# Graph network layer with normalised edge messages, node sums and residual norm

A Trainium2 kernel in Tile, and a series of changes to it. Each change is traced through the code, then its result is given.

The fast path projects node features on TensorE, splits the results into three bf16 parts and keeps those for the edge windows in DRAM tables. It walks the 100000 edges in 196 pieces of up to four 128-edge tiles: `edge_hot` builds one-hot rows, `edges` accumulates edge and node products in PSUM, and `evict` copies them to `hs_all`. The generator `places` ranks every edge within its source block and writes row numbers to `place_i`, which the indirect DMAs of `scatters` use to sort message rows into `sorted_d`. Those rows are read back by pairs of blocks, normalised, summed per node and finished with the residual norm. Code order of the accesses to each tile gives the semaphores and slot releases; generators advanced by `run` interleave the stages, and `general_path` is a second implementation in plain chunk loops.

## The inputs

The reference program's inputs, by name, type and shape:

~~~text
x: float32 [6250, 128]
src: int32 [100000]
dst: int32 [100000]
edge_attr_128: float32 [100000, 128]
L0_gnn_W: float32 [384, 128]
L0_gnn_b: float32 [128]
L0_gnn_gamma: float32 [128]
L0_gnn_beta: float32 [128]
~~~

## The kernel

This version passes the check below. Parts that the changes do not touch are left out, as marked.

~~~python
from contextlib import ExitStack
import concourse.bass as bass
import concourse.tile as tile
from concourse import mybir
from concourse._compat import with_exitstack
from concourse.masks import make_identity
F32 = mybir.dt.float32
BF16 = mybir.dt.bfloat16
F16 = mybir.dt.float16
I32 = mybir.dt.int32
AF = mybir.ActivationFunctionType
ALU = mybir.AluOpType
AX = mybir.AxisListType
P = 128
D = 128
LN_EPS = 1e-5
N = 6250
E = 100000
TILES = 782
LAST = E - (TILES - 1) * P
NB, BN = 50, 125
RUN = 8
NPAD = 6400
PT = 4
WN = 42
TABLES = [(0, 512), (0, 1536), (0, NPAD)]
PIECES = 196
TABLE_FROM = [0, 13, 45, PIECES]
HALF = PIECES // 2
BANKS = {"hp": 2, "sel": 3, "tr": 1}
SPLITS = [(168, 4, 320, [8, 12, 24, 44, 44, 36]),
# ... lines 32 to 37 left out
EARLY = 19
TMAX = 44
BY_PE = 4
DIRECT = 2
FIRST = 20
FN = 4
PG = 7
PG_AT = 192
XG = 4
ROW = 132
ACW = 130
MAGIC = 12582912.0
BIG = 1.0e4
TINY = 1.0e-12
# ... lines 52 to 57 left out
def dram_ap(t, offset, ap):
    return bass.AP(tensor=t.tensor, offset=t.offset + offset, ap=ap)
def col_bc(t, n):
    return t.unsqueeze(2).to_broadcast([t.shape[0], t.shape[1], n])
def row_bc(t, n):
    return t.unsqueeze(1).to_broadcast([t.shape[0], n, t.shape[1]])
def flat(t):
    return t.rearrange("p t d -> p (t d)")
def fast_path(ctx, tc, io, bad_d, found):
    nc = tc.nc
    first_tile = first_tiles()
    const = ctx.enter_context(tc.tile_pool(name="const", bufs=1))
    dram = ctx.enter_context(tc.tile_pool(name="dram", bufs=1, space=bass.MemoryType.DRAM))
    psum = ctx.enter_context(tc.tile_pool(name="psum", bufs=1, space=bass.MemoryType.PSUM))
    xb_d = [dram.tile([3, hi - lo, D], BF16, name=f"xb_d{k}") for k, (lo, hi) in enumerate(TABLES)]
    written = mybir.DependencyInfo(mybir.DependencyClass.Sync, mybir.DependencyReason.DATA)
    done = []
    def pe(i, cost=1):
        done.append((i.ins, cost))
        return i
    drel_d = dram.tile([PIECES, PT * P], BF16, name="drel_d")
    sorted_d = [dram.tile([NB * k * P + n * P, ROW], F32, name=f"sorted{s}")
                for s, (n, k, _, _) in enumerate(SPLITS)]
    tabs = ctx.enter_context(tc.tile_pool(name="tabs", bufs=1))
    place_pool = ctx.enter_context(tc.tile_pool(name="place", bufs=1))
    edge = ctx.enter_context(tc.tile_pool(name="edge", bufs=2))
    early = ExitStack()
    setup = early.enter_context(tc.tile_pool(name="setup", bufs=1))
    proj_pool = early.enter_context(tc.tile_pool(name="proj", bufs=2))
    xT_of = {}
    def load_x(g, k):
        xT = proj_pool.tile([P, XG * P], F32, name="xT", bufs=3)
        n = min(XG * P, (NPAD, TABLES[1][1])[k] - g * XG * P)
        nc.sync.dma_start(xT[:, :n], io[("xT", "xN")[k]][:, g * XG * P:g * XG * P + n])
        xT_of[g, k] = xT
    n0 = FIRST
    b_bc = const.tile([P, D], F32, name="b_bc")
    gamma_bc = const.tile([P, D], F32, name="gamma_bc")
    beta_bc = const.tile([P, D], F32, name="beta_bc")
    w3 = const.tile([P, 3, D], F32, name="w3")
    w_in = io["W"].rearrange("(k p) d -> p k d", p=P)
    src_i = setup.tile([P, TILES], I32, name="src_i")
    dst_i = setup.tile([HALF, 2, PT * P], I32, name="dst_i")
    base_i = setup.tile([1, PIECES], I32, name="base_i")
    dst0_i = setup.tile([1, BY_PE, PT * P], I32, name="dst0_i")
    DG = 2
    held = {}
    def edge_feats(q):
        t0 = q * PT
        g = min(DG, PIECES - q)
        eT = edge.tile([P, DG * PT * P], F32, name="eT", bufs=3)
# ... lines 109 to 112 left out
    eps = const.tile([P, 1], F32, name="eps")
# ... lines 114 to 117 left out
    gamma_r = const.tile([1, D], F32, name="gamma_r")
    x0 = setup.tile([P, P], F32, name="x0")
# ... lines 120 to 124 left out
    warm = const.tile([P, 1], F32, name="warm")
# ... lines 126 to 141 left out
    iota_i = const.tile([P, P], I32, name="iota_i")
    nc.gpsimd.iota(iota_i, pattern=[[1, P]], base=0, channel_multiplier=0)
    part_i = const.tile([P, 1], I32, name="part_i")
    nc.gpsimd.iota(part_i, pattern=[[1, 1]], base=0, channel_multiplier=1)
    ident = const.tile([P, P], F32, name="ident")
    make_identity(nc, ident)
    spare_i = setup.tile([P, TMAX], I32, name="spare_i")
    nc.gpsimd.iota(spare_i, pattern=[[P, TMAX]], base=0, channel_multiplier=1)
    ones_h = const.tile([P, P], BF16, name="ones_h")
    nc.vector.memset(ones_h, 1.0)
    iota_row = const.tile([P, P], F32, name="iota_row")
    beside_t = psum.tile([P, 512], F32, name="beside")
    beside, counts = beside_t[:, :PG_AT], beside_t[:, PG_AT:]
    iota_p, zero_p, at = beside[:, 0:P], beside[:, P:P + 1], beside[:, P + 8:P + 8 + NB]
    part = const.tile([P, 1], F32, name="part")
    before = const.tile([P, P], BF16, name="before")
    ident_h = const.tile([P, P], BF16, name="ident_h")
    ident_f16 = const.tile([P, P], F16, name="ident_f16")
    twice_f16 = const.tile([P, P], F16, name="twice_f16")
    minus_f16 = const.tile([P, P], F16, name="minus_f16")
    minus_h = const.tile([P, P], BF16, name="minus_h")
    spare = const.tile([P, TMAX], F32, name="spare")
    part_w = const.tile([P, 1], F32, name="part_w")
    over_w = const.tile([P, 2], F32, name="over_w")
    def constants():
# ... lines 167 to 171 left out
        nc.vector.tensor_scalar(minus_h, ident, -1.0, None, op0=ALU.mult)
    def more_constants():
        nc.vector.tensor_copy(ident_h, ident)
        nc.vector.tensor_copy(ident_f16, ident)
        nc.vector.tensor_scalar(over_w[:, 0:1], part, WN - 0.5, float(WN), op0=ALU.is_gt,
                                op1=ALU.mult)
        nc.vector.tensor_scalar(over_w[:, 1:2], part, 2 * WN - 0.5, float(WN), op0=ALU.is_gt,
                                op1=ALU.mult)
        nc.vector.tensor_tensor(part_w, part, over_w[:, 0:1], op=ALU.subtract)
        nc.vector.tensor_tensor(part_w, part_w, over_w[:, 1:2], op=ALU.subtract)
    def late_constants():
        nc.vector.tensor_scalar(minus_f16, ident, -1.0, None, op0=ALU.mult)
        nc.vector.tensor_scalar(twice_f16, ident, 2.0, None, op0=ALU.mult)
    empty = const.tile([P, RUN, ROW], F32, name="empty")
    none = const.tile([P, 2], F32, name="none")
    nc.vector.memset(none[:, 0:1], 0.0)
    nc.vector.memset(none[:, 1:2], 200.0)
    def clean():
        nc.scalar.copy(flat(empty), none[:, 0:1].to_broadcast([P, RUN * ROW]))
        nc.scalar.copy(empty[:, :, D], none[:, 1:2].to_broadcast([P, RUN]))
# ... lines 192 to 198 left out
    sgn = const.tile([P, D], F32, name="sgn")
    wsum = const.tile([P, 4], F32, name="wsum")
    wmean = const.tile([P, 4], F32, name="wmean")
    w = const.tile([P, 3, D], F32, name="w")
    bias = const.tile([P, D], F32, name="bias")
    sgn_r = const.tile([1, D], BF16, name="sgn_r")
    def signs():
# ... lines 206 to 208 left out
        spread = psum.tile([P, 512], F32, name="pa")[:, :D]
        nc.tensor.matmul(spread, ones_h[0:1, :], sgn_r, start=True, stop=True)
        nc.scalar.copy(sgn, spread)
    def weights(j0, j1):
        nc.vector.tensor_reduce(wsum[:, j0:j1], w3[:, j0:j1, :], axis=AX.X, op=ALU.add)
        nc.vector.tensor_scalar(wmean[:, j0:j1], wsum[:, j0:j1], 1.0 / D, None, op0=ALU.mult)
# ... lines 215 to 217 left out
    def weight_sums(j):
        junk = setup.tile([P, D], F32, name=f"junk{j}")
        nc.scalar.activation(junk, w3[:, j, :], AF.Identity, accum_out=wsum[:, j:j + 1])
# ... lines 221 to 225 left out
    xb0 = setup.tile([P, 3, D], BF16, name="xb0")
    def first_rows():
        ps = psum.tile([P, XG, P], F32, name="tr", bufs=BANKS["tr"])[:, 0, :]
        nc.tensor.matmul(ps, x0, w[:, 1, :], start=True, stop=True, skip_group_check=True)
        yield
        for i in range(3):
            nc.scalar.copy(xb0[:, i, :], ps)
            if i < 2:
                yield
                nc.tensor.matmul(ps, minus_h, xb0[:, i, :], start=False, stop=True,
                                 skip_group_check=True)
        yield
# ... lines 238 to 242 left out
    bkt = const.tile([P, TILES], F32, name="bkt")
    bkt_h = const.tile([P, TILES], BF16, name="bkt_h")
    sloc = const.tile([P, TILES], F32, name="sloc")
    src_f = setup.tile([P, TILES], F32, name="src_f")
    def source_blocks(t0, t1, part=None):
        c = slice(t0, t1)
        if part != 1:
# ... lines 250 to 252 left out
    def source_rows(c):
# ... lines 254 to 259 left out
        nc.vector.tensor_copy(bkt_h[:, c], bkt[:, c])
    def source_places(t0, t1, c):
        nc.vector.tensor_scalar(src_f[:, c], bkt[:, c], 0.5, -0.25, op0=ALU.mult, op1=ALU.add)
        nc.vector.tensor_scalar(src_f[:, c], src_f[:, c], MAGIC, None, op0=ALU.add)
# ... lines 264 to 273 left out
    bad = const.tile([P, 8], F32, name="bad")
    nc.vector.memset(bad, 0.0)
    ones_f = const.tile([P, 1], F32, name="ones_f")
    nc.vector.memset(ones_f, 1.0)
    drel = setup.tile([HALF, 2, PT * P], BF16, name="drel")
    minus0 = setup.tile([HALF, 2], F32, name="minus0")
    drel0 = setup.tile([1, BY_PE, PT * P], BF16, name="drel0")
    minus00 = setup.tile([1, BY_PE], F32, name="minus00")
    def first_windows(h0, h1):
        for h in range(h0, h1):
            if h < DIRECT:
                nc.scalar.copy(drel0[:, h, :], dst0_i[:, h, :])
                continue
            if h == DIRECT:
                nc.scalar.mul(minus00, dst0_i[:, :, 0], -1.0)
            nc.scalar.activation(drel0[:, h, :], dst0_i[:, h, :], AF.Identity,
                                 bias=minus00[:, h:h + 1])
    def windows():
        nc.scalar.mul(minus0, dst_i[:, :, 0], -1.0)
        for h in range(2):
            nc.scalar.activation(drel[:, h, :], dst_i[:, h, :], AF.Identity,
                                 bias=minus0[:, h:h + 1])
        nc.scalar.dma_start(drel_d.rearrange("(p h) e -> p (h e)", h=2), flat(drel))
    def check_windows():
        ends = setup.tile([HALF, 2, 2], F32, name="ends")
        nc.vector.tensor_reduce(ends[:, :, 0], dst_i, axis=AX.X, op=ALU.min)
        nc.vector.tensor_reduce(ends[:, :, 1], dst_i, axis=AX.X, op=ALU.max)
        nc.vector.tensor_scalar(bad[0:1, 6:6 + DIRECT], ends[0:1, 0:DIRECT, 1], P - 0.5, None,
                                op0=ALU.is_gt)
        for h in range(2):
            nc.vector.tensor_scalar(ends[:, h, :], ends[:, h, :], minus0[:, h:h + 1], None,
                                    op0=ALU.add)
        nc.vector.tensor_scalar(ends[:, :, 0], ends[:, :, 0], 0.0, None, op0=ALU.is_lt)
        nc.vector.tensor_scalar(ends[:, :, 1], ends[:, :, 1], WN - 0.5, None, op0=ALU.is_gt)
        for h in range(2):
            nc.vector.tensor_tensor(bad[:HALF, h:h + 1], ends[:, h, 0:1], ends[:, h, 1:2],
                                    op=ALU.add)
    base_f = setup.tile([1, PIECES], F32, name="base_f")
    base_t = setup.tile([1, PIECES], F32, name="base_t")
    base_c = const.tile([1, PIECES], I32, name="base_c")
    pieces_of = list(zip(TABLE_FROM, TABLE_FROM[1:]))
    def bases(k):
        if 0 in k:
            nc.vector.tensor_copy(base_f, base_i)
        for i in k:
            (q0, q1), (lo, hi) = pieces_of[i], TABLES[i]
            nc.vector.tensor_scalar(base_t[:, q0:q1], base_f[:, q0:q1], float(lo), float(hi - WN),
                                    op0=ALU.max, op1=ALU.min)
            nc.vector.tensor_scalar(base_c[:, q0:q1], base_t[:, q0:q1], -float(lo), None,
                                    op0=ALU.add)
    def check_bases():
        nc.vector.tensor_tensor(base_t, base_t, base_f, op=ALU.not_equal)
        nc.vector.tensor_reduce(bad[0:1, 3:4], base_t.unsqueeze(1), axis=AX.X, op=ALU.add)
    xa = tabs.tile([P, NB, 3 * D], BF16, name="xa")
    acc = tabs.tile([P, NB, ACW], F32, name="acc")
    n_proj = [-(-NB // XG), TABLES[1][1] // (XG * P)]
    n_banks = 0
    def store_part(xb_t, i):
        nc.sync.dma_start(dram_ap(xb_d[0], i * TABLES[0][1] * D, [[XG * D, P], [1, XG * D]]),
                          flat(xb_t[:, i]))
    def project(g, k):
        nonlocal n_banks
        t0 = g * XG
        m = XG if k == 1 else min(XG, NB - t0)
        xT = xT_of[g, k % 2]
        name = ("sel", "sel", "tr", "sel")[n_banks % 4]
        n_banks += 1
        ps = psum.tile([P, XG, P], F32, name=name, bufs=BANKS[name])
        for j in range(m):
            nc.tensor.matmul(ps[:, j, :], xT[:, j * P:(j + 1) * P], w[:, min(k, 1), :],
                             start=j == 0, stop=j == m - 1, skip_group_check=True)
        yield
        full = ps[:, :m, :]
        if k == 0:
            o = [xa[:, t0:t0 + m, i * D:(i + 1) * D] for i in range(3)]
            nc.vector.tensor_tensor(full, full, row_bc(bias, m), op=ALU.add)
            yield
        else:
            xb_t = proj_pool.tile([P, 3, XG, D], BF16, name="xb", bufs=4)
            o = [xb_t[:, i, :m, :] for i in range(3)]
        for i in range(2):
            nc.scalar.copy(o[i], full)
            if g == 0 and k == 1:
                store_part(xb_t, i)
            yield
            nc.tensor.matmul(full, minus_h, o[i], start=False, stop=True, skip_group_check=True)
            yield
        if g == 0 and k == 1:
            nc.scalar.copy(o[2], full)
            store_part(xb_t, 2)
            yield
            nc.sync.dma_start(
                dram_ap(xb_d[1], 0, [[XG * D, P], [TABLES[1][1] * D, 3], [1, XG * D]]),
                xb_t.rearrange("p i t d -> p i (t d)"))
            return
        nc.vector.tensor_copy(o[2], full)
        yield
        if k == 1:
            n0 = g * XG * P
            for (lo, hi), t in zip(TABLES[:2], xb_d):
                if lo <= n0 < hi:
                    nc.sync.dma_start(
                        dram_ap(t, (n0 - lo) * D, [[XG * D, P], [(hi - lo) * D, 3], [1, XG * D]]),
                        xb_t.rearrange("p i t d -> p i (t d)"))
        if k == 2:
            nc.sync.dma_start(
                dram_ap(xb_d[2], t0 * D, [[NB * D, P], [NPAD * D, 3], [1, m * D]]),
                xb_t[:, :, :m, :].rearrange("p i t d -> p i (t d)"))
        yield
    room = [const.tile([P, NB], F32, name=f"room{s}") for s in range(len(SPLITS))]
    place_i = const.tile([P, TILES], I32, name="place_i")
    for r in room:
        nc.vector.memset(r, -1.0)
    def places(s, t0, T):
        cap = SPLITS[s][1] * P
        oh = place_pool.tile([P, NB, TMAX], BF16, name="oh")
        sc = place_pool.tile([P, NB, TMAX], F16, name="sc")
        far = place_pool.tile([P, NB, TMAX], F16, name="far")
# ... lines 392 to 406 left out
        end = place_pool.tile([P, NB + 1], F32, name="end")
        nc.vector.memset(end[:, 0:1], 0.0)
        nc.vector.tensor_copy(end[:, 1:], sc_v[:, :, T - 1])
        cnt = place_pool.tile([P, NB], BF16, name="cnt")
        nc.vector.tensor_tensor(cnt, end[:, 1:], end[:, :NB], op=ALU.subtract)
        yield
        ps = counts
        nc.tensor.matmul(ps[:, 0:NB], before, cnt, start=True, stop=True)
        nc.tensor.matmul(ps[:, NB:2 * NB], ones_h, cnt, start=True, stop=True)
        yield
        nc.vector.tensor_tensor(at, room[s], ps[:, 0:NB], op=ALU.add)
        nc.vector.tensor_tensor(room[s], room[s], ps[:, NB:2 * NB], op=ALU.add)
        nc.vector.tensor_tensor(at, at, end[:, :NB], op=ALU.subtract)
        for b0, b1 in parts:
            nc.vector.tensor_tensor(far_v[:, b0:b1, :], oh_v[:, b0:b1, :],
                                    col_bc(at[:, b0:b1], T), op=ALU.mult)
            if not early:
                nc.scalar.activation(flat(sc_v[:, b0:b1, :]), flat(sc_v[:, b0:b1, :]), AF.Square)
            yield
        if early:
            nc.vector.tensor_tensor(sc_v, sc_v, oh_v, op=ALU.mult)
        pos_t = place_pool.tile([P, TMAX], F32, name="pos")
# ... lines 429 to 433 left out
        else:
# ... lines 435 to 440 left out
            for k, (wt, v, back) in enumerate(terms):
                for b in range(0, NB, PG):
# ... lines 443 to 446 left out
                    nc.tensor.matmul(sums[:, skip:c1 - c0], wt, row,
                                     start=(k == 0 and b == 0),
                                     stop=(k == len(terms) - 1 and b + PG >= NB),
                                     skip_group_check=True)
            yield
            nc.vector.tensor_reduce(pos, sums[:, :PG * T].rearrange("p (g t) -> p t g", g=PG),
                                    axis=AX.X, op=ALU.add)
        place = place_pool.tile([P, TMAX], F32, name="place")
        over = place_pool.tile([P, TMAX], F32, name="over")
        if early:
            nc.vector.scalar_tensor_tensor(place[:, :T], pos, 2.0, bkt[:, t0:t0 + T],
                                           op0=ALU.mult, op1=ALU.add)
            nc.vector.tensor_scalar(over[:, :T], pos, cap - 0.5, None, op0=ALU.is_gt)
        else:
            nc.vector.scalar_tensor_tensor(place[:, :T], pos, 1.0, bkt[:, t0:t0 + T],
                                           op0=ALU.add, op1=ALU.add)
            nc.vector.tensor_scalar(over[:, :T], pos, 2.0 * cap - 2.0, None, op0=ALU.is_gt)
        other = place_pool.tile([P, TMAX], F32, name="other")
        nc.vector.scalar_tensor_tensor(other[:, :T], spare[:, :T],
                                       float(NB * cap + (t0 - first_tile[s]) * P),
                                       place[:, :T], op0=ALU.add, op1=ALU.subtract)
        nc.vector.tensor_tensor(other[:, :T], other[:, :T], over[:, :T], op=ALU.mult)
        nc.vector.tensor_tensor(place_i[:, t0:t0 + T], place[:, :T], other[:, :T], op=ALU.add)
        yield
    def check_early():
        n = place_pool.tile([P, NB], F32, name="n_edges")
        nc.vector.tensor_scalar(n, room[0], SPLITS[0][2] - 0.5, None, op0=ALU.is_gt)
        nc.vector.tensor_reduce(bad[:, 4:5], n.unsqueeze(1), axis=AX.X, op=ALU.max)
    def check_room(s):
        for s, r in [(s, room[s])]:
            _, k, f, _ = SPLITS[s]
            n = place_pool.tile([P, NB], F32, name="n_edges")
            nc.vector.tensor_scalar(n, r, 1.0, None, op0=ALU.add)
            lo = place_pool.tile([P, NB], F32, name="lo")
            nc.vector.tensor_scalar(lo, n, float(f), None, op0=ALU.is_lt)
            nc.vector.scalar_tensor_tensor(lo, n, float(k * P), lo, op0=ALU.is_gt, op1=ALU.add)
            red = place_pool.tile([P, 1], F32, name="red")
            nc.vector.tensor_reduce(red, lo.unsqueeze(1), axis=AX.X, op=ALU.max)
            nc.vector.tensor_tensor(bad[:, 2:3], bad[:, 2:3], red, op=ALU.add)
    def flags():
        found.append(nc.values_load(
            bad_d[0:1, 0:1], min_val=0, max_val=1 << 20,
            skip_runtime_bounds_check_because="a sum of small counts"))
    def all_checks():
        nc.tensor.matmul(counts[0:1, 0:8], ones_f, bad, start=True, stop=True)
        bad_n = const.tile([1, 1], F32, name="bad_n")
        nc.vector.tensor_reduce(bad_n, counts[0:1, 0:8].unsqueeze(1), axis=AX.X, op=ALU.add)
        nc.vector.tensor_copy(bad_d, bad_n)
    HS, HG = 9, 3
    hs_of = [const.tile([P, HG * PT, ROW], F32, name=f"hs{i}") for i in range(HS // HG)]
# ... lines 497 to 499 left out
    def fill(q, n):
        r, t0 = q % HS, q * PT
        m = min(n * PT, TILES - t0)
        j = r % HG * PT
        nc.scalar.copy(hs_of[r // HG][:, j:j + m, D], sloc[:, t0:t0 + m])
    def edge_loads(q):
        if q % DG or q >= PIECES:
            return
        t0 = q * PT
        g = min(DG, PIECES - q)
        if ("eT", q // DG) not in held:
            edge_feats(q)
        db = edge.tile([P, DG * PT * P], BF16, name="db", bufs=3)
        if q >= BY_PE:
            c1 = g * PT * P
            nc.sync.dma_start(
                db[:, :c1], dram_ap(drel_d, t0 * P, [[0, P], [1, c1]]))
        held[q // DG] = (held.pop(("eT", q // DG)), db)
    def edge_window(q):
        if q >= PIECES or q < DIRECT:
            return
        k = sum(q >= x for x in TABLE_FROM[1:])
        base = nc.values_load(base_c[0:1, q:q + 1], engines=[mybir.EngineType.SP],
                              min_val=0, max_val=TABLES[k][1] - TABLES[k][0] - WN,
                              skip_runtime_bounds_check_because="kept inside the table")
        win = edge.tile([P, D], BF16, name="win", bufs=6)
        i = nc.sync.dma_start(win[:3 * WN, :], xb_d[k][:, bass.ds(base, WN), :])
        held["win", q] = win
        return i
    def hot_row(q):
        db = psum.tile([P, PT * P], F32, name="sel", bufs=BANKS["sel"])
        nc.tensor.matmul(db, ones_h[0:1, :], drel0[0:1, q, :], start=True, stop=True)
        held["row", q] = db
    def edge_hot(q):
        if q >= PIECES:
            return
        m = min(PT, TILES - q * PT)
        c0 = q % DG * PT * P
        db = held[q // DG][1][:, c0:c0 + m * P]
        if q < BY_PE:
            if ("row", q) not in held:
                hot_row(q)
            db = held.pop(("row", q))
        oh = edge.tile([P, PT * P], BF16, name="ohd", bufs=3)
        nc.vector.tensor_scalar(oh[:, :m * P], db, part if q < DIRECT else part_w, None,
                                op0=ALU.is_equal)
        held["oh", q] = oh
    def edges(s, q):
        t0 = q * PT
        m = min(PT, TILES - t0)
        c0 = q % DG * PT * P
        eT = held[q // DG][0][:, c0:c0 + m * P]
        oh, win = held.pop(("oh", q)), held.pop(("win", q), None)
        hp = psum.tile([P, PT, P], F32, name="hp", bufs=2)
        for j in range(m):
            at = slice(j * P, (j + 1) * P)
            pe(nc.tensor.matmul(hp[:, j, :], eT[:, at], w[:, 2, :], start=j == 0, stop=False,
                                skip_group_check=True), 4)
        for j in range(m):
            at = slice(j * P, (j + 1) * P)
            if q < DIRECT:
                for i in range(3):
                    pe(nc.tensor.matmul(hp[:, j, :], oh[:, at], xb0[:, i, :], start=False,
                                        stop=j == m - 1 and i == 2, skip_group_check=True))
                continue
            pe(nc.tensor.matmul(hp[:, j, :], oh[:3 * WN, at], win[:3 * WN, :],
                                start=False, stop=j == m - 1, skip_group_check=True))
        held["hp", q] = hp
    def evict(s, q):
        t0 = q * PT
        m = min(PT, TILES - t0)
        hs, hp = hs_all[q % HS], held.pop(("hp", q))
        if q % HG == 0:
            fill(q, HG)
        nc.scalar.copy(hs[:, :m, 0:D], hp[:, :m, :])
        waiting.extend((s, q, j) for j in range(m))
    TIE = (12, 195)
    waiting = []
    def scatters(n, tied):
        total, seen, at = sum(c for _, c in done), 0, []
        for i, c in done:
            seen += c
            while len(at) < n and seen * n >= (len(at) + 1) * total:
                at.append(i)
        done.clear()
        for k, (s, q, j) in enumerate(waiting[:n]):
            t = q * PT + j
            parts = P if t < TILES - 1 else LAST
            i = nc.gpsimd.indirect_dma_start(
                out=sorted_d[s][:, :],
                out_offset=bass.IndirectOffsetOnAxis(ap=place_i[:parts, t:t + 1], axis=0),
                in_=hs_all[q % HS][:parts, j, :], in_offset=None,
            )
            if tied:
                tc.add_manual_dep(i.ins, at[k].name, written, reason="rows behind products")
            tc.declare_no_dep(i.ins, group=f"scatter{s}", reason="rows of different edges")
            tc.add_to_no_dep_group(f"scatter{s}", i.ins)
            if q < EARLY:
                tc.declare_no_dep(i.ins, group="clear", reason="see check_early")
                tc.add_to_no_dep_group("early", i.ins)
        del waiting[:n]
    late = {}
    def open_late():
        early.close()
        late["blk"] = ctx.enter_context(tc.tile_pool(name="blk", bufs=2))
        late["fin"] = ctx.enter_context(tc.tile_pool(name="fin", bufs=2))
        late["turn"] = 0
        late["msg"] = [late["blk"].tile([P, KMAX, ACW], F32, name=f"msg{i}", bufs=1)
# ... lines 608 to 610 left out
        for _ in range(BANKS["sel"]):
            sel = psum.tile([P, PT, P], F32, name="sel", bufs=BANKS["sel"])
            nc.tensor.matmul(flat(sel), ones_h, row_bc(ones_h, PT), start=True, stop=True)
    KMAX = 2 * max(k for _, k, _, _ in SPLITS)
    MS = 2
    cut = const.tile([P, D], F32, name="cut")
    g2 = const.tile([P, D], F32, name="g2")
    beta2 = const.tile([P, D], F32, name="beta2")
    rg = const.tile([P, D], F32, name="rg")
# ... lines 620 to 630 left out
    AB = 4
# ... lines 632 to 636 left out
    def acc_scale(i0, i1):
        if i0 == 0:
            nc.vector.memset(acc[:, :, D:ACW], 0.0)
            late["rg"] = psum.tile([P, PT, P], F32, name="sel", bufs=BANKS["sel"])[:, 0, :]
# ... lines 641 to 646 left out
    def load_pairs(s, p, n):
        k = 2 * SPLITS[s][1]
        rows = late["blk"].tile([P, KMAX, ROW], F32, name="hl", bufs=4)
# ... lines 650 to 654 left out
    class Pairs:
# ... lines 656 to 662 left out
        def block(self, j):
            return 2 * (self.p + j // self.kp) + j % 2
        def ones(self):
            blk, k = late["blk"], self.k
            self.hl = loaded.pop((self.s, self.p))
            self.ohe = blk.tile([P, KMAX, P], F32, name="ohe", bufs=4)
# ... lines 669 to 671 left out
        def turn(self):
            self.ohn = late["blk"].tile([P, KMAX, P], BF16, name="ohn", bufs=2)
            half = self.ohe.bitcast(BF16)
            for j0, m in [(0, self.k)]:
                tr = psum.tile([P, PT, P], F32, name="tr", bufs=BANKS["tr"]).bitcast(BF16)
# ... lines 677 to 680 left out
        def turned(self):
            nc.scalar.copy(self.ohn[:, :self.k, :], self.tr[:, :self.k, :])
        def seed(self, g):
            j0, m = self.groups[g]
            self.sel[g] = psum.tile([P, PT, P], F32, name="sel", bufs=BANKS["sel"])
            nc.scalar.copy(self.sel[g][:, :m, :], self.hl[:, j0:j0 + m, 0:D])
        def pick(self, g):
# ... lines 688 to 690 left out
            else:
                name = "hp" if (g + self.p * len(self.groups)) % 2 else "sel"
                sel = psum.tile([P, PT, P], F32, name=name, bufs=BANKS[name])
# ... lines 694 to 702 left out
        def square(self, g):
            blk, m = late["blk"], self.groups[g][1]
            ss = blk.tile([P, PT], F32, name="ss", bufs=4)
            sq = blk.tile([P, PT, P], F32, name="sq")
# ... lines 707 to 709 left out
            std = blk.tile([P, PT], F32, name="std", bufs=4)
            nc.scalar.activation(std[:, :m], ss[:, :m], AF.Sqrt, bias=eps, scale=1.0 / D)
            self.std[g] = std
        def root(self, g):
            m = self.groups[g][1]
            self.rstd[g] = late["blk"].tile([P, PT], F32, name="rstd", bufs=4)
# ... lines 716 to 722 left out
        def sums(self, i=0):
            k = self.kp
            pa_t = psum.tile([P, 512], F32, name="pa")
# ... lines 726 to 736 left out
    def beta_row():
        nc.vector.tensor_copy(beta_p, beta_bc)
    class Unit:
# ... lines 740 to 744 left out
        def load(self):
            self.hl = late["blk"].tile([P, KMAX, ROW], F32, name="hl", bufs=4)
# ... lines 747 to 751 left out
        def ones(self):
            k = self.k
            self.ohe = late["blk"].tile([P, KMAX, P], F32, name="ohe", bufs=4)
# ... lines 755 to 757 left out
        def turn(self):
            self.ohn = late["blk"].tile([P, KMAX, P], BF16, name="ohn", bufs=2)
            half = self.ohe.bitcast(BF16)
            tr = psum.tile([P, PT, P], F32, name="tr", bufs=BANKS["tr"]).bitcast(BF16)
# ... lines 762 to 764 left out
        def turned(self):
            nc.scalar.copy(self.ohn[:, :self.k, :], self.tr[:, :self.k, :])
        def seed(self, g, engine):
            j0, m = g * self.kp, self.kp
            name = "hp" if (self.p0 + g) % 4 == 3 else "sel"
            sel = psum.tile([P, PT, P], F32, name=name, bufs=BANKS[name])
# ... lines 771 to 786 left out
        def square(self):
            blk = late["blk"]
            ss = blk.tile([P, KMAX], F32, name="ss8", bufs=3)
            for g in range(self.n):
                sq = blk.tile([P, PT, P], F32, name="sq")
# ... lines 792 to 795 left out
            self.std = blk.tile([P, KMAX], F32, name="std8", bufs=3)
            nc.scalar.activation(self.std[:, :self.k], ss[:, :self.k], AF.Sqrt, bias=eps,
                                 scale=1.0 / D)
        def root(self):
            self.rstd = late["blk"].tile([P, KMAX], F32, name="rstd8", bufs=3)
# ... lines 801 to 809 left out
        def sums(self, g):
            if (self.p0 + g) % 2:
                pa_t = psum.tile([P, PT, P], F32, name="hp", bufs=BANKS["hp"])
                pa = flat(pa_t)
            else:
                pa = psum.tile([P, 512], F32, name="pa")
# ... lines 816 to 826 left out
        def begin(self, engine):
            b0, m = self.b0, self.m
            y = late["fin"].tile([P, FN, D], F32, name="y", bufs=4)
            self.y = y[:, :m, :]
            engine.tensor_tensor(self.y, acc[:, b0:b0 + m, 0:D], row_bc(g2, m), op=ALU.mult)
        def stats(self):
            self.total = late["fin"].tile([P, FN], F32, name="total", bufs=4)
# ... lines 834 to 838 left out
        def var(self):
            fin = late["fin"]
            fsq = late["blk"].tile([P, PT, P], F32, name="sq")
            var = fin.tile([P, FN], F32, name="var", bufs=2)
# ... lines 843 to 845 left out
            self.fstd = fin.tile([P, FN], F32, name="fstd", bufs=3)
            nc.scalar.activation(self.fstd[:, :self.m], var[:, :self.m], AF.Sqrt, bias=eps,
                                 scale=1.0 / D ** 3)
        def norm(self):
            fin, m = late["fin"], self.m
            self.frstd = fin.tile([P, FN], F32, name="frstd", bufs=3)
            nc.vector.reciprocal(self.frstd[:, :m], self.fstd[:, :m])
            self.shift = fin.tile([P, FN], F32, name="shift", bufs=3)
# ... lines 854 to 870 left out
    n_split = len(SPLITS)
    def run(g, n=1):
        for _ in range(n):
            next(g, None)
# ... lines 875 to 886 left out
    def warm_up(n):
        for _ in range(n):
            ps = psum.tile([P, PT, P], F32, name="hp", bufs=2)
# ... lines 890 to 899 left out
    warm_up(2)
    hot_row(0)
    source_blocks(0, n0)
    first, second = pieces[0][1], pieces[1][1]
    run(first, 3)
    rows0 = first_rows()
    run(rows0)
    run(first)
    run(rows0, 3)
    edge_loads(0)
    edge_hot(0)
    nc.vector.tensor_copy(spare, spare_i)
    run(first, 3)
    more_constants()
    edges(0, 0)
    first_windows(1, DIRECT + 1)
    hot_row(1)
    evict(0, 0)
    scatters(PT, False)
    groups = [project(0, 1)]
    run(groups[0])
    edge_hot(1)
    bases([0])
    run(second, 2)
    edges(0, 1)
    run(groups[0])
    evict(0, 1)
    scatters(PT, False)
    run(groups[0], 2)
    run(second)
    hot_row(DIRECT)
    run(groups[0], 2)
    edge_loads(2)
    run(groups[0])
    edge_window(2)
    load_x(0, 0)
    first_windows(DIRECT + 1, BY_PE)
    windows()
# ... lines 938 to 940 left out
    n_todo = len(todo)
    others = {1: lambda: (bases(range(1, len(TABLES))), late_loads(), clean()),
              8: lambda: source_blocks(8 * n0, 316), 16: lambda: source_blocks(316, 472),
              24: lambda: source_blocks(472, 628), 32: lambda: source_blocks(628, TILES),
# ... lines 945 to 971 left out
    TWINS = 8
# ... lines 973 to 980 left out
    n_steps = 0
    def second(step):
        return lambda x: step(x) if len(x.groups) > 1 else None
    def single(step):
        return lambda x: step(x) if len(x.groups) == 1 else None
    def lone(step):
        return second(lambda x: step(x) if x.n == 1 else None)
    def twin(step):
        return second(lambda x: step(x) if x.n > 1 else None)
    FLOW = [(15, twin(lambda x: x.add(1))), (14, twin(lambda x: x.add(0))),
# ... lines 991 to 1017 left out
    LEAD, ENDQ, ENDS = 6, 1, 0
    LAG = 5
# ... lines 1020 to 1029 left out
    def clear_pairs(s, n):
        for p0 in range(cleared[s], min(cleared[s] + n, NB // 2)):
            i = clear(s, p0, 1, nc.sync)
            if s == 0:
                tc.declare_no_dep(i.ins, group="early", reason="see check_early")
                tc.add_to_no_dep_group("clear", i.ins)
            cleared[s] = p0 + 1
    ahead = 3
    for s, (n_tiles, _, _, _) in enumerate(SPLITS):
        p0, p1 = first_tile[s] // PT, -(-first_tile[s + 1] // PT)
        slots = p1 - p0
        for i in range(slots):
            q = p0 + i
            for g in groups:
                run(g)
            while ahead <= min(q + 4, 3 + q + q // 3):
                edge_loads(ahead)
                edge_window(ahead)
                ahead += 1
            if s + 1 < n_split and i >= slots - (30 if s else 26):
                clear_pairs(s + 1, 1 if slots > NB // 2 else 2)
            edge_hot(q + 2)
            if q >= DIRECT:
                edges(s, q)
            for g in groups:
                run(g)
            n = steps_due(q + 1) - n_steps
            work(min(n, 1))
            if q >= DIRECT:
                evict(s, q)
            if not TIE[0] <= q < TIE[1]:
                scatters(len(waiting), False)
            for g in steps_at.pop(q, []):
                run(g)
            work(n - 1)
            if TIE[0] < q < TIE[1]:
                scatters(len(waiting) - PT, True)
            if s == 0:
                if todo and q >= DIRECT and q % 4 != 3:
# ... lines 1069 to 1085 left out
    def at(i):
        return 0 <= i < n
# ... lines 1088 to 1177 left out
def gnn_resnorm_kernel(ctx, tc, io):
    nc = tc.nc
    keep = ctx.enter_context(tc.tile_pool(name="keep", bufs=1))
    bad_t = keep.tile([1, 1], I32, name="bad_t")
# ... lines 1182 to 1187 left out
G_CHUNK = 16
G_GROUP = 4
G_NODES = 8
def general_path(ctx, tc, io):
# ... lines 1192 to 1195 left out
    const = ctx.enter_context(tc.tile_pool(name="g_const", bufs=1))
    dram = ctx.enter_context(tc.tile_pool(name="g_dram", bufs=1, space=bass.MemoryType.DRAM))
    psum = ctx.enter_context(tc.tile_pool(name="g_psum", bufs=2, space=bass.MemoryType.PSUM))
    xa_d = dram.tile([N, D], F32, name="g_xa_d")
    xb_d = dram.tile([N, D], F32, name="g_xb_d")
    tables = [dram.tile([n_rows, D], F32, name=f"g_acc{k}") for k in range(G_GROUP)]
    groups = [(b0, min(G_NODES, NB - b0)) for b0 in range(0, NB, G_NODES)]
    def by_block(t, b0, n):
        return dram_ap(t, b0 * D, [[NB * D, BN], [D, n], [1, D]])
    x_sb = const.tile([P, NB, D], F32, name="g_x_sb")
    nc.sync.dma_start(flat(x_sb), io["xblk"])
    ident = const.tile([P, P], F32, name="g_ident")
    make_identity(nc, ident)
    wn = const.tile([P, 2, D], F32, name="g_wn")
    nc.scalar.dma_start(wn, io["W"][0:2 * D, :].rearrange("(k p) d -> p k d", p=P))
    we = const.tile([P, D], F32, name="g_we")
    nc.scalar.dma_start(we, io["W"][2 * D:3 * D, :])
    b_bc = const.tile([P, D], F32, name="g_b_bc")
    gamma_bc = const.tile([P, D], F32, name="g_gamma_bc")
    beta_bc = const.tile([P, D], F32, name="g_beta_bc")
    for t, v in ((b_bc, io["b"]), (gamma_bc, io["gamma"]), (beta_bc, io["beta"])):
        nc.scalar.dma_start(t, dram_ap(v, 0, [[0, P], [1, D]]))
    eps = const.tile([P, 1], F32, name="g_eps")
    nc.vector.memset(eps, LN_EPS)
    kmm = const.tile([P, P], I32, name="g_kmm")
    nc.gpsimd.iota(kmm, pattern=[[-1, P]], base=0, channel_multiplier=1)
    before = const.tile([P, P], F32, name="g_before")
    nc.vector.tensor_scalar(before, kmm, 0.0, None, op0=ALU.is_ge)
    spare_i = const.tile([P, 1], I32, name="g_spare_i")
    nc.gpsimd.iota(spare_i, pattern=[[1, 1]], base=N, channel_multiplier=1)
    spare = const.tile([P, 1], F32, name="g_spare")
    nc.vector.tensor_copy(spare, spare_i)
    with tc.tile_pool(name="g_node", bufs=2) as node:
        zero = node.tile([P, zrows * D], F32, name="g_zero", bufs=1)
# ... lines 1230 to 1232 left out
        for b0, n in groups:
            xa = node.tile([P, G_NODES, D], F32, name="g_xa")
            xb = node.tile([P, G_NODES, D], F32, name="g_xb")
            for j in range(n):
                pt = psum.tile([P, G_GROUP, D], F32, name="g_pt")
                nc.tensor.transpose(pt[:, 0, :BN], x_sb[:BN, b0 + j, :], ident[:BN, :BN])
                xT = node.tile([P, D], F32, name="g_xT")
                nc.scalar.copy(xT[:, :BN], pt[:, 0, :BN])
                ph = psum.tile([P, G_GROUP, D], F32, name="g_ph")
                nc.tensor.matmul(ph[:BN, 0:2, :], xT[:, :BN], wn, start=True, stop=True)
                nc.vector.tensor_tensor(xa[:BN, j, :], ph[:BN, 0, :], b_bc[:BN], op=ALU.add)
                nc.scalar.copy(xb[:BN, j, :], ph[:BN, 1, :])
            for t, o in ((xa, xa_d), (xb, xb_d)):
                nc.sync.dma_start(by_block(o, b0, n), t[:BN, :n, :])
    chunks = []
    e0 = 0
    while e0 < E:
        n = min(G_CHUNK, (E - e0) // P)
        parts = P if n else E - e0
        chunks.append((e0, parts, max(n, 1)))
        e0 += parts * max(n, 1)
    def rows_ap(t, row0, parts, per_part, row):
        return dram_ap(t, row0 * row, [[per_part * row, parts], [1, per_part * row]])
    with tc.tile_pool(name="g_load", bufs=2) as load, tc.tile_pool(name="g_work", bufs=2) as work:
        for e0, parts, n in chunks:
            et = load.tile([P, G_CHUNK, D], F32, name="g_et")
            nc.sync.dma_start(flat(et[:parts, :n, :]), rows_ap(ea, e0, parts, n, D))
            si = load.tile([P, G_CHUNK], I32, name="g_si")
            nc.sync.dma_start(si[:parts, :n], rows_ap(src, e0, parts, n, 1))
            di = load.tile([P, G_CHUNK], I32, name="g_di")
            nc.sync.dma_start(di[:parts, :n], rows_ap(dst, e0, parts, n, 1))
            srow = load.tile([P, P * G_CHUNK], I32, name="g_srow")
            nc.sync.dma_start(srow[:parts, :parts * n],
                              dram_ap(src, e0, [[0, parts], [1, parts * n]]))
            srow_t = srow[:parts, :parts * n].rearrange("k (p j) -> k j p", j=n)
            sf = load.tile([P, G_CHUNK], F32, name="g_sf")
            nc.vector.tensor_copy(sf[:parts, :n], si[:parts, :n])
            soff = load.tile([P, G_CHUNK], F32, name="g_soff")
            nc.vector.tensor_scalar(soff[:parts, :n], sf[:parts, :n], spare[:parts], None,
                                    op0=ALU.subtract)
            for j0 in range(0, n, G_GROUP):
                m = min(G_GROUP, n - j0)
                ga = work.tile([P, G_GROUP, D], F32, name="g_ga")
                gb = work.tile([P, G_GROUP, D], F32, name="g_gb")
# ... lines 1277 to 1283 left out
                same = work.tile([P, G_GROUP, P], F32, name="g_same")
                count = work.tile([P, G_GROUP], F32, name="g_count")
# ... lines 1286 to 1291 left out
                first = work.tile([P, G_GROUP], F32, name="g_first")
# ... lines 1293 to 1296 left out
                idx = work.tile([P, G_GROUP], I32, name="g_idx")
                nc.vector.tensor_scalar(idx[:parts, :m], first[:parts, :m], spare[:parts], None,
                                        op0=ALU.add)
                pt = psum.tile([P, G_GROUP, D], F32, name="g_pt")
# ... lines 1301 to 1303 left out
                eT = work.tile([P, G_GROUP, P], F32, name="g_eT")
                nc.scalar.copy(eT[:, :m, :parts], pt[:, :m, :parts])
                ph = psum.tile([P, G_GROUP, D], F32, name="g_ph")
# ... lines 1307 to 1313 left out
                st = work.tile([P, G_GROUP, 6], F32, name="g_st")
                mv = work.tile([P, G_GROUP, 2], F32, name="g_mv")
# ... lines 1316 to 1318 left out
                std = work.tile([P, G_GROUP], F32, name="g_std")
                nc.scalar.activation(std[:parts, :m], mv[:parts, :m, 1], AF.Sqrt, bias=eps[:parts])
                rstd = work.tile([P, G_GROUP], F32, name="g_rstd")
                nc.vector.reciprocal(rstd[:parts, :m], std[:parts, :m])
                z = work.tile([P, G_GROUP, D], F32, name="g_z")
# ... lines 1324 to 1332 left out
                msg = work.tile([P, G_GROUP, D], F32, name="g_msg")
                nc.scalar.activation(msg[:parts, :m, :], z[:parts, :m, :], AF.Relu)
                pm = psum.tile([P, G_GROUP, D], F32, name="g_pm")
# ... lines 1336 to 1338 left out
                sums = work.tile([P, G_GROUP, D], F32, name="g_sums")
# ... lines 1340 to 1346 left out
    with tc.tile_pool(name="g_fin", bufs=2) as fin:
        for b0, n in groups:
            accs = []
            for k, t in enumerate(tables):
                a = fin.tile([P, G_NODES, D], F32, name=f"g_a{k}")
                (nc.sync, nc.scalar)[k % 2].dma_start(a[:BN, :n, :], by_block(t, b0, n))
                accs.append(a[:BN, :n, :])
            a0 = accs[0]
            for a in accs[1:] + [x_sb[:BN, b0:b0 + n, :]]:
                nc.vector.tensor_tensor(a0, a0, a, op=ALU.add)
            st = fin.tile([P, G_NODES, 6], F32, name="g_fst")
            mv = fin.tile([P, G_NODES, 2], F32, name="g_fmv")
# ... lines 1359 to 1361 left out
            std = fin.tile([P, G_NODES], F32, name="g_fstd")
            nc.scalar.activation(std[:BN, :n], mv[:BN, :n, 1], AF.Sqrt, bias=eps[:BN])
            rstd = fin.tile([P, G_NODES], F32, name="g_frstd")
            nc.vector.reciprocal(rstd[:BN, :n], std[:BN, :n])
            y = fin.tile([P, G_NODES, D], F32, name="g_y")
            for j in range(n):
                nc.vector.tensor_scalar(y[:BN, j, :], a0[:, j, :], mv[:BN, j, 0:1],
                                        rstd[:BN, j:j + 1], op0=ALU.subtract, op1=ALU.mult)
            nc.sync.dma_start(io["out"][:BN, b0 * D:(b0 + n) * D], flat(y[:BN, :n, :]))
def kernel(**inputs):
    import numpy as np
    import concourse.bacc as bacc
    from concourse.bass_utils import run_bass_kernel_spmd
    a = {k: np.asarray(v) for k, v in inputs.items()}
    x, src, dst, ea = a["x"], a["src"], a["dst"], a["edge_attr_128"]
    assert x.shape == (N, D) and ea.shape == (E, D)
    pad = TILES * P - E
    xp = np.zeros((P * NB, D), x.dtype)
    xp[:N] = x
    xblk = xp.reshape(P, NB * D)
    xT = xp.reshape(P, NB, D).transpose(2, 1, 0).reshape(D, NB * P)
    n_all = TABLES[1][1]
    xN = np.zeros((n_all, D), x.dtype)
    xN[:] = x[:n_all]
    xN = xN.reshape(n_all // (XG * P), P, XG, D).transpose(3, 0, 2, 1).reshape(D, n_all)
    srcT = np.pad(src, (0, pad)).reshape(TILES, P).T
    eT = np.pad(ea, ((0, pad), (0, 0))).T
    dstC = np.pad(dst, (0, PIECES * PT * P - E), mode="edge").reshape(PIECES, PT * P)
    arrays = {
        "x": x, "src": src, "dst": dst, "ea": ea, "W": a["L0_gnn_W"], "b": a["L0_gnn_b"],
        "gamma": a["L0_gnn_gamma"], "beta": a["L0_gnn_beta"], "xT": xT, "xN": xN,
        "x0": x[:P].T, "xblk": xblk, "srcT": srcT, "eT": eT, "dstC": dstC.reshape(HALF, 2, PT * P),
        "base": dstC[:, 0].reshape(1, PIECES),
    }
    arrays = {f"in_{k}": np.ascontiguousarray(v) for k, v in arrays.items()}
    nc = bacc.Bacc("TRN2", target_bir_lowering=False, num_devices=1)
    io = {k[3:]: nc.dram_tensor(k, v.shape, mybir.dt.from_np(v.dtype), kind="ExternalInput").ap()
          for k, v in arrays.items()}
    io["out"] = nc.dram_tensor("out", (P, NB * D), F32, kind="ExternalOutput").ap()
    with tile.TileContext(nc) as tc:
        gnn_resnorm_kernel(tc, io)
    r = run_bass_kernel_spmd(nc, [arrays], core_ids=[0])
    return r.results[0]["out"].reshape(P * NB, D)[:N]
~~~

## The check

Each version is built for the chip and then run in the instruction-level simulator with its race detector on. The run must end, and the outputs must be finite and agree with the reference within bounds. A version can fail by a data race (a PSUM bank conflict among them), a semaphore race, a deadlock, NaN or inf, wrong values, a read of memory that it has not written, or a refusal by the build. The simulator fills memory that was never written with NaN and refuses most reads of bytes that still belong to an earlier tile. Tile gives a tile its slot at its first write; tiles of one tag take their slots in the order in which the code first writes them, while other ready work may be reordered; a deadlock over slots is found when the kernel is built.

## Change 1, to the kernel above

~~~diff
--- before.py
+++ after.py
@@ -37,8 +37,8 @@
           (82, 2, 128, [42, 40])]
 EARLY = 19
 TMAX = 44
-BY_PE = 4
-DIRECT = 2
+BY_PE = 6
+DIRECT = 3
 FIRST = 20
 FN = 4
 PG = 7
@@ -298,8 +298,10 @@
         ends = setup.tile([HALF, 2, 2], F32, name="ends")
         nc.vector.tensor_reduce(ends[:, :, 0], dst_i, axis=AX.X, op=ALU.min)
         nc.vector.tensor_reduce(ends[:, :, 1], dst_i, axis=AX.X, op=ALU.max)
-        nc.vector.tensor_scalar(bad[0:1, 6:6 + DIRECT], ends[0:1, 0:DIRECT, 1], P - 0.5, None,
-                                op0=ALU.is_gt)
+        for h in range(2):
+            n = (DIRECT + 1 - h) // 2
+            nc.vector.tensor_scalar(bad[0:n, 6 + h:7 + h], ends[0:n, h:h + 1, 1], P - 0.5, None,
+                                    op0=ALU.is_gt)
         for h in range(2):
             nc.vector.tensor_scalar(ends[:, h, :], ends[:, h, :], minus0[:, h:h + 1], None,
                                     op0=ALU.add)
@@ -415,8 +417,9 @@
         nc.tensor.matmul(ps[:, NB:2 * NB], ones_h, cnt, start=True, stop=True)
         yield
         nc.vector.tensor_tensor(at, room[s], ps[:, 0:NB], op=ALU.add)
-        nc.vector.tensor_tensor(room[s], room[s], ps[:, NB:2 * NB], op=ALU.add)
         nc.vector.tensor_tensor(at, at, end[:, :NB], op=ALU.subtract)
+        if t0:
+            nc.vector.tensor_tensor(room[s], room[s], ps[:, NB:2 * NB], op=ALU.add)
         for b0, b1 in parts:
             nc.vector.tensor_tensor(far_v[:, b0:b1, :], oh_v[:, b0:b1, :],
                                     col_bc(at[:, b0:b1], T), op=ALU.mult)
@@ -452,21 +455,22 @@
             nc.vector.tensor_reduce(pos, sums[:, :PG * T].rearrange("p (g t) -> p t g", g=PG),
                                     axis=AX.X, op=ALU.add)
         place = place_pool.tile([P, TMAX], F32, name="place")
-        over = place_pool.tile([P, TMAX], F32, name="over")
         if early:
             nc.vector.scalar_tensor_tensor(place[:, :T], pos, 2.0, bkt[:, t0:t0 + T],
                                            op0=ALU.mult, op1=ALU.add)
-            nc.vector.tensor_scalar(over[:, :T], pos, cap - 0.5, None, op0=ALU.is_gt)
         else:
             nc.vector.scalar_tensor_tensor(place[:, :T], pos, 1.0, bkt[:, t0:t0 + T],
                                            op0=ALU.add, op1=ALU.add)
-            nc.vector.tensor_scalar(over[:, :T], pos, 2.0 * cap - 2.0, None, op0=ALU.is_gt)
+        top = cap - 0.5 if early else 2.0 * cap - 2.0
         other = place_pool.tile([P, TMAX], F32, name="other")
         nc.vector.scalar_tensor_tensor(other[:, :T], spare[:, :T],
                                        float(NB * cap + (t0 - first_tile[s]) * P),
                                        place[:, :T], op0=ALU.add, op1=ALU.subtract)
-        nc.vector.tensor_tensor(other[:, :T], other[:, :T], over[:, :T], op=ALU.mult)
+        nc.vector.scalar_tensor_tensor(other[:, :T], pos, top, other[:, :T], op0=ALU.is_gt,
+                                       op1=ALU.mult)
         nc.vector.tensor_tensor(place_i[:, t0:t0 + T], place[:, :T], other[:, :T], op=ALU.add)
+        if t0 == 0:
+            nc.vector.tensor_tensor(room[s], room[s], ps[:, NB:2 * NB], op=ALU.add)
         yield
     def check_early():
         n = place_pool.tile([P, NB], F32, name="n_edges")
@@ -545,6 +549,9 @@
                                 op0=ALU.is_equal)
         held["oh", q] = oh
     def edges(s, q):
+        for _ in edge_parts(q):
+            pass
+    def edge_parts(q):
         t0 = q * PT
         m = min(PT, TILES - t0)
         c0 = q % DG * PT * P
@@ -555,6 +562,8 @@
             at = slice(j * P, (j + 1) * P)
             pe(nc.tensor.matmul(hp[:, j, :], eT[:, at], w[:, 2, :], start=j == 0, stop=False,
                                 skip_group_check=True), 4)
+            if q == 0:
+                yield
         for j in range(m):
             at = slice(j * P, (j + 1) * P)
             if q < DIRECT:
@@ -565,6 +574,7 @@
             pe(nc.tensor.matmul(hp[:, j, :], oh[:3 * WN, at], win[:3 * WN, :],
                                 start=False, stop=j == m - 1, skip_group_check=True))
         held["hp", q] = hp
+        yield
     def evict(s, q):
         t0 = q * PT
         m = min(PT, TILES - t0)
@@ -903,38 +913,51 @@
     first, second = pieces[0][1], pieces[1][1]
     run(first, 3)
     rows0 = first_rows()
-    run(rows0)
     run(first)
-    run(rows0, 3)
     edge_loads(0)
     edge_hot(0)
+    parts0 = edge_parts(0)
+    run(rows0, 3)
+    run(parts0, 2)
+    run(rows0)
+    run(parts0, 2)
+    run(parts0)
     nc.vector.tensor_copy(spare, spare_i)
     run(first, 3)
-    more_constants()
-    edges(0, 0)
-    first_windows(1, DIRECT + 1)
+    first_windows(1, 2)
     hot_row(1)
     evict(0, 0)
     scatters(PT, False)
+    edge_hot(1)
+    more_constants()
+    edges(0, 1)
+    first_windows(2, DIRECT)
+    evict(0, 1)
+    scatters(PT, False)
     groups = [project(0, 1)]
     run(groups[0])
-    edge_hot(1)
-    bases([0])
     run(second, 2)
-    edges(0, 1)
-    run(groups[0])
-    evict(0, 1)
-    scatters(PT, False)
+    hot_row(2)
     run(groups[0], 2)
     run(second)
-    hot_row(DIRECT)
+    run(second)
     run(groups[0], 2)
     edge_loads(2)
+    edge_hot(2)
+    edges(0, 2)
+    bases([0])
     run(groups[0])
-    edge_window(2)
+    evict(0, 2)
+    run(second, 4)
+    scatters(PT, False)
+    edge_window(DIRECT)
+    edge_window(DIRECT + 1)
+    first_windows(DIRECT, DIRECT + 1)
+    edge_hot(DIRECT)
     load_x(0, 0)
+    edge_loads(4)
+    windows()
     first_windows(DIRECT + 1, BY_PE)
-    windows()
     todo = [(g, 1) for g in range(1, n_proj[1])]
     todo += [(g, k) for g in range(n_proj[0]) for k in (2, 0)]
     loads = {2 * g + n_proj[1] - 4: (g, 0) for g in range(1, n_proj[0])}
@@ -1034,7 +1057,7 @@
                 tc.declare_no_dep(i.ins, group="early", reason="see check_early")
                 tc.add_to_no_dep_group("clear", i.ins)
             cleared[s] = p0 + 1
-    ahead = 3
+    ahead = DIRECT + 2
     for s, (n_tiles, _, _, _) in enumerate(SPLITS):
         p0, p1 = first_tile[s] // PT, -(-first_tile[s + 1] // PT)
         slots = p1 - p0
@@ -1048,7 +1071,8 @@
                 ahead += 1
             if s + 1 < n_split and i >= slots - (30 if s else 26):
                 clear_pairs(s + 1, 1 if slots > NB // 2 else 2)
-            edge_hot(q + 2)
+            if q + 2 > DIRECT:
+                edge_hot(q + 2)
             if q >= DIRECT:
                 edges(s, q)
             for g in groups:
~~~

The change raises `DIRECT` to 3 and `BY_PE` to 6, reorders the start-up around a steppable `edge_parts`, and has `places` add the first piece's counts to `room[0]` last. Two things are to be checked: whether `counts` keeps those counts until that addition and `second` reads `room[0]` after it, and whether `xb_d[0]` has all three parts stored before `edge_window(DIRECT)` reads it.

The first piece's two matmuls write columns 0 to 99 of `counts`, which are columns 192 to 291 of `beside_t`. `at` is columns 136 to 185, so its VectorE writes miss the counts. Pieces that go on to matmuls into `sums` add at once under `if t0:`; the first takes `pos` from the `if t0 == 0:` side and adds behind its `place_i` line, with no yield between. Seven steps of `first`, 3 + 1 + 3, precede the first `scatters`, the same seven after which the kernel above reads columns 0 to 3. `run(second, 2)` stands behind them, so its count matmuls wait for that read of `counts` and its `at` line for the new `room[0]`.

`project(0, 1)` stores its parts in steps 2, 4 and 6, and the start-up runs 1 + 2 + 2 + 1 = 6 steps ahead of `edge_window(DIRECT)`. Each `store_part` fills 512 rows of 128 elements. `bases([0])` stands above the window too and bounds the base by 470, so 42 rows stay inside. The window's DMA reads a tile with three earlier writers and waits for each one's completion.

Verdict: it passes the check.

Result: the version passed the check.

## Change 2, on top of change 1

~~~diff
--- before.py
+++ after.py
@@ -417,9 +417,8 @@
         nc.tensor.matmul(ps[:, NB:2 * NB], ones_h, cnt, start=True, stop=True)
         yield
         nc.vector.tensor_tensor(at, room[s], ps[:, 0:NB], op=ALU.add)
+        nc.vector.tensor_tensor(room[s], room[s], ps[:, NB:2 * NB], op=ALU.add)
         nc.vector.tensor_tensor(at, at, end[:, :NB], op=ALU.subtract)
-        if t0:
-            nc.vector.tensor_tensor(room[s], room[s], ps[:, NB:2 * NB], op=ALU.add)
         for b0, b1 in parts:
             nc.vector.tensor_tensor(far_v[:, b0:b1, :], oh_v[:, b0:b1, :],
                                     col_bc(at[:, b0:b1], T), op=ALU.mult)
@@ -455,9 +454,11 @@
             nc.vector.tensor_reduce(pos, sums[:, :PG * T].rearrange("p (g t) -> p t g", g=PG),
                                     axis=AX.X, op=ALU.add)
         place = place_pool.tile([P, TMAX], F32, name="place")
+        over = place_pool.tile([P, TMAX], F32, name="over")
         if early:
             nc.vector.scalar_tensor_tensor(place[:, :T], pos, 2.0, bkt[:, t0:t0 + T],
                                            op0=ALU.mult, op1=ALU.add)
+            nc.vector.tensor_scalar(over[:, :T], pos, cap - 0.5, None, op0=ALU.is_gt)
         else:
             nc.vector.scalar_tensor_tensor(place[:, :T], pos, 1.0, bkt[:, t0:t0 + T],
                                            op0=ALU.add, op1=ALU.add)
@@ -581,7 +582,8 @@
         hs, hp = hs_all[q % HS], held.pop(("hp", q))
         if q % HG == 0:
             fill(q, HG)
-        nc.scalar.copy(hs[:, :m, 0:D], hp[:, :m, :])
+        for j0, j1 in [(0, 2), (2, m)] if q == 0 else [(0, m)]:
+            nc.scalar.copy(hs[:, j0:j1, 0:D], hp[:, j0:j1, :])
         waiting.extend((s, q, j) for j in range(m))
     TIE = (12, 195)
     waiting = []
~~~

The change adds the counts to `room[s]` right after `at` reads it, writes an `over` tile in the early branch, and splits the `evict` copy of piece 0 in two. Two things are to be checked: whether `place_i` still gets correct rows with `over` written only in that branch, and whether both copies into `hs_all[0]` land before the scatters read their rows.

The mask on `other` comes from `pos` and `top`, in the call with `op0=ALU.is_gt` ahead of the `place_i` line, so the `over` tile of the early branch alters no row. The two `evict` copies cover tiles 0 and 1, then 2 and 3, of `hs_all[0]`; both stand ahead of the `scatters` that read them, which wait for both.

The addition behind `at` has now lost its guard, while `places` still ends with `if t0 == 0:` and the same addition. With c a block's count in tiles 0 to 7, the first piece takes `room[0]` from -1 to -1 + 2c. `second` loads that into `at`, so its ranks begin at 2c, and ranks c to 2c - 1 of each block receive no edge.

Clears spare those ranks: `check_early` flags an early rank of 320 (`SPLITS[0][2]`) or more, so that clears of the ranks from there on may run unordered beside early scatters, and `check_room` flags a block with fewer than 320 edges. The first piece spreads 1024 edges over 50 blocks, about 20 each, so the gaps lie below 320. Reading the pairs back from `sorted_d[0]` meets unwritten rows, NaN here and stale bytes on a chip.

Verdict: it produces NaN or inf.

Result: the version produced NaN or inf.

~~~text
NonfiniteError: sorted0_71 has 4752 nan elements, 3.515625%
~~~

## Change 3, on top of change 1

~~~diff
--- before.py
+++ after.py
@@ -581,7 +581,8 @@
         hs, hp = hs_all[q % HS], held.pop(("hp", q))
         if q % HG == 0:
             fill(q, HG)
-        nc.scalar.copy(hs[:, :m, 0:D], hp[:, :m, :])
+        for j0, j1 in [(0, 2), (2, m)] if q == 0 else [(0, m)]:
+            nc.scalar.copy(hs[:, j0:j1, 0:D], hp[:, j0:j1, :])
         waiting.extend((s, q, j) for j in range(m))
     TIE = (12, 195)
     waiting = []
@@ -1057,7 +1058,7 @@
                 tc.declare_no_dep(i.ins, group="early", reason="see check_early")
                 tc.add_to_no_dep_group("clear", i.ins)
             cleared[s] = p0 + 1
-    ahead = DIRECT + 2
+    ahead = 3
     for s, (n_tiles, _, _, _) in enumerate(SPLITS):
         p0, p1 = first_tile[s] // PT, -(-first_tile[s + 1] // PT)
         slots = p1 - p0
@@ -1071,8 +1072,7 @@
                 ahead += 1
             if s + 1 < n_split and i >= slots - (30 if s else 26):
                 clear_pairs(s + 1, 1 if slots > NB // 2 else 2)
-            if q + 2 > DIRECT:
-                edge_hot(q + 2)
+            edge_hot(q + 2)
             if q >= DIRECT:
                 edges(s, q)
             for g in groups:
~~~

The change splits the `evict` copy of piece 0 in two, starts `ahead` at 3, and calls `edge_hot(q + 2)` for every `q`. Two things are to be checked: whether the slots of `eT`, `win`, `ohd` and `sel` taken by repeated calls come free without waiting on later work, and whether `held` gives `edges` for pieces 3 and 4 their own complete tiles.

With `ahead = 3`, trips 0 and 1 repeat `edge_window` for pieces 3 and 4, `edge_loads(4)`, and `edge_hot` for 2 and 3. A replaced tile has no reader, so its own write releases it. `win` has six slots and seven first writes before `edges` of piece 3 (3, 4, 3, 4, 5, 6, 7); the first two free themselves. The second `eT` of piece 4 and the `eT` of piece 6 take the slot of pieces 0 and 1, whose matmuls stand earlier, and the replaced one. `ohd` has three slots, for 3, 4 and 5. Each repeated `sel` row is read by `is_equal` in the same call, and `groups[0]` last touched its bank in step 6 of the start-up.

`edge_loads(3)` returns at `q % DG`, so piece 3 slices columns 512 to 1023 of `held[1]`, loaded by `edge_loads(2)`, with the second `("oh", 3)` and `("win", 3)`. Piece 4 takes the reloaded `held[2]`, the second `("win", 4)`, and `("oh", 4)` set once at `q = 2`. The repeats read the same `drel0` and `base_c`, so each tile is complete and the same.

Verdict: it passes the check.

Result: the version passed the check.

## Change 4, on top of change 1

~~~diff
--- before.py
+++ after.py
@@ -581,7 +581,8 @@
         hs, hp = hs_all[q % HS], held.pop(("hp", q))
         if q % HG == 0:
             fill(q, HG)
-        nc.scalar.copy(hs[:, :m, 0:D], hp[:, :m, :])
+        for j0, j1 in [(0, 2), (2, m)] if q == 0 else [(0, m)]:
+            nc.scalar.copy(hs[:, j0:j1, 0:D], hp[:, j0:j1, :])
         waiting.extend((s, q, j) for j in range(m))
     TIE = (12, 195)
     waiting = []
@@ -948,8 +949,8 @@
     bases([0])
     run(groups[0])
     evict(0, 2)
+    scatters(PT, False)
     run(second, 4)
-    scatters(PT, False)
     edge_window(DIRECT)
     edge_window(DIRECT + 1)
     first_windows(DIRECT, DIRECT + 1)
~~~

The change splits the `evict` copy of piece 0 in two and issues the scatters of piece 2 before `run(second, 4)` instead of after it. Two things are to be checked: whether `place_i` columns 8 to 11 are written before those scatters read them as offsets, and whether both copies into `hs_all[0]` land before the scatters of piece 0 read their rows.

At the moved `scatters(PT, False)`, `waiting` holds the four tiles of piece 2, t = 8 to 11, and each indirect DMA takes `place_i[:parts, t:t + 1]` as offsets. `second` writes these columns with t0 = 8 and T = 12, in `nc.vector.tensor_tensor(place_i[:, t0:t0 + T], place[:, :T], other[:, :T], op=ALU.add)`. That line lies behind the yields after `cnt`, after the count matmuls, in each round of `parts` and after the `sums` matmuls. `second` has taken 2 + 1 + 1 = 4 steps, so it is suspended in front of the line, and `run(second, 4)`, which reaches it, now follows the scatters.

A read is ordered behind the writes that precede it in the code. Here the write comes later, so it is the write that waits for the scatters. GpSimd fetches offsets from columns that hold nothing yet; on a chip the rows would go to arbitrary places.

The two copies of piece 0 cover tiles 0 and 1, then 2 and 3, of `hs_all[0]`. Both stand ahead of the first `scatters`, which wait for them, so only the offsets of piece 2 are broken.

Verdict: it reads memory that it has not written, or goes out of bounds.

Result: the version read memory that it had not written, or went out of bounds.

~~~text
RuntimeError: Attempt to read data for sbuf tensor place_i_190 (id: 71) accessed memory that's uninitialized
~~~
